# A change to a kernel

A Trainium2 kernel in raw Bass. Each change is traced through the code before it is run; then its result is given, and at the end why.

## The inputs

From the reference program:

~~~python
kernel_name = 'mk_decoder_preln_d1_seqx_r4_3ccc3a'
~~~

The reference program's inputs, by name, type and shape:

~~~text
x: float32 [16, 128, 1024]
ctx_4096: float32 [16, 128, 1024]
L0_attn_w_q_down: float32 [1024, 384]
L0_attn_w_q_up_nope: float32 [384, 4096]
L0_attn_w_q_up_rope: float32 [384, 2048]
L0_attn_w_kv_down: float32 [1024, 128]
L0_attn_w_k_rope: float32 [1024, 64]
L0_attn_w_uk: float32 [4096, 128]
L0_attn_w_uv: float32 [4096, 128]
L0_attn_w_out: float32 [4096, 1024]
L0_ffn_k0: bool [1024, 1024]
L0_ffn_s0: float32 []
L0_ffn_k1: bool [1024, 1024]
L0_ffn_s1: float32 []
L0_ffn_k2: bool [1024, 1024]
L0_ffn_s2: float32 []
~~~

## The kernel

This version passes the check below. Parts that the changes do not touch are left out, as marked.

~~~python
from contextlib import ExitStack
import numpy as np
import concourse.bass as bass
from concourse import mybir
F32 = mybir.dt.float32
F32R = mybir.dt.float32r
BF16 = mybir.dt.bfloat16
U8 = mybir.dt.uint8
I32 = mybir.dt.int32
ACT = mybir.ActivationFunctionType
ALU = mybir.AluOpType
AX_X = mybir.AxisListType.X
P = 128
BATCHES, SEQ, D = 16, 128, 1024
TOKENS = BATCHES * SEQ
KT = D // P
HEADS, QL, KVL, DN, DR, DV = 32, 384, 128, 128, 64, 128
QT = QL // P
HALF = DR // 2
QUAD = P // HALF
QUADS = HEADS // QUAD
PAIR = 2
PAIRS = HEADS // PAIR
CH = 512
CHUNKS = TOKENS // CH
BPC = CH // SEQ
GROUPS = 2
CPG = CHUNKS // GROUPS
BPG = BATCHES // GROUPS
# ... lines 30 to 32 left out
HEAD_W = QL + KVL + KVL + D
CQ_HI, CQ_LO = 0, QT * CH
KT_HI, KT_LO = 2 * QT * CH, 2 * QT * CH + CH
KV_HI, KV_LO = KT_LO + CH, KT_LO + 2 * CH
KR_HI, KR_LO = KT_LO + 3 * CH, KT_LO + 4 * CH
PACK = KR_LO + CH
def as_f32(ap):
    return ap.bitcast(F32)
# ... lines 41 to 44 left out
def project(nc, x, w_down, consts, tok_d):
    WC = 5 * P
    ctx = ExitStack()
    with ctx:
# ... lines 49 to 52 left out
        def sem(name):
            return ctx.enter_context(nc.semaphore(name))
# ... lines 55 to 57 left out
        ident = sb("pj_ident", [P, P])
# ... lines 59 to 76 left out
        w_in, const_in, x_in = sem("pj_w_in"), sem("pj_const_in"), sem("pj_x_in")
# ... lines 78 to 86 left out
        x_chunks = x.rearrange("(c b p) d -> c p b d", c=CHUNKS, p=P)
        block = ctx.enter_context(nc.Block())
        @block.sync
        def _(sp):
            sp.dma_start(ident[:], consts["ident"]).then_inc(const_in, 16)
            sp.dma_start(k_tab[:], consts["k_tab"]).then_inc(const_in, 16)
            sp.dma_start(xin[:], x_chunks[0]).then_inc(x_in, 16)
            sp.dma_start(w_raw[:], w_down).then_inc(w_in, 16)
            def store(c):
# ... lines 96 to 98 left out
                sp.dma_start(tok_d[c], as_f32(pack[:])).then_inc(stored, 16)
            with sp.Fori(0, CHUNKS - 1) as c:
                sp.wait_ge(hn_ready, BPC * (c + 1))
                sp.dma_start(xin[:], x_chunks[c + 1]).then_inc(x_in, 16)
                store(c)
            store(CHUNKS - 1)
            sp.wait_ge(stored, 16 * CHUNKS)
        @block.gpsimd
        def _(pool):
            pool.memset(as_f32(pack[DR:P, KR_LO:KR_LO + CH]), 0.0).then_inc(zeroed, 1)
        @block.scalar
        def _(act):
# ... lines 111 to 116 left out
            def chunk(c, last):
# ... lines 118 to 136 left out
                act.activation(pack[:, KV_HI:KV_HI + CH], kv_turned[:], ACT.Copy).then_inc(kv_hi, 1)
                act.wait_ge(rot_ready, c + 1)
                act.activation(pack[0:DR, KR_HI:KR_HI + CH], k_rot[:], ACT.Copy)
                act.activation(pack[DR:P, KR_HI:KR_HI + CH], k_rot[:], ACT.Copy).then_inc(kr_hi, 1)
# ... lines 141 to 144 left out
        def _(dve):
            def normalise(c):
# ... lines 147 to 163 left out
            dve.tensor_tensor(w_lo[:], w_raw[:], as_f32(w_hi[:]), ALU.subtract).then_inc(w_lo_done, 1)
            def chunk(c, last):
                for z in range(2 * BPC):
                    t, half = z // 2, z % 2
                    dve.wait_ge(turn_hi, 2 * BPC * c + z + 1)
                    at = (slice(None), slice(half * 4, half * 4 + 4), slice(t * P, (t + 1) * P))
                    dve.tensor_tensor(hT_lo[at], turned[z % 2][:].rearrange("p (k s) -> p k s", k=4),
                                      as_f32(hT_hi[at]), ALU.subtract).then_inc(turn_lo, 1)
# ... lines 172 to 184 left out
                dve.tensor_tensor(pack[:, KV_LO:KV_LO + CH], kv_turned[:],
                                  as_f32(pack[:, KV_HI:KV_HI + CH]), ALU.subtract).then_inc(kv_lo, 1)
# ... lines 187 to 192 left out
                dve.wait_ge(const_in, 32)
# ... lines 194 to 196 left out
                dve.tensor_tensor(k_rot[:], k_cos[:], k_sin[:], ALU.add).then_inc(rot_ready, 1)
                dve.wait_ge(rot_ready, c + 1)
                dve.wait_ge(kr_hi, c + 1)
                dve.tensor_tensor(pack[0:DR, KR_LO:KR_LO + CH], k_rot[:],
                                  as_f32(pack[0:DR, KR_HI:KR_HI + CH]), ALU.subtract).then_inc(kr_lo, 1)
# ... lines 202 to 205 left out
        def _(pe):
            pe.wait_ge(const_in, 32)
# ... lines 208 to 241 left out
def absorb(nc, w_heads, w_rope, wabs_d, wvo_d, wqr_d):
    ctx = ExitStack()
    with ctx:
        def sb(name, shape, dt=F32):
            return ctx.enter_context(nc.sbuf_tensor(name, shape, dt))
        def sem(name):
            return ctx.enter_context(nc.semaphore(name))
        UK, UV, OUT = QL, QL + KVL, QL + 2 * KVL
        raw = [sb(f"ab_raw{i}", [P, PAIR, HEAD_W]) for i in range(2)]
        hi = [sb(f"ab_hi{i}", [P, PAIR, HEAD_W], F32R) for i in range(2)]
        lo = [sb(f"ab_lo{i}", [P, PAIR, HEAD_W], F32R) for i in range(2)]
# ... lines 253 to 255 left out
        rope = sb("ab_rope", [P, 2, QT, 2, P], F32R)
# ... lines 257 to 259 left out
        rope_in, rope_hi, rope_lo, rope_out = (sem(f"ab_rope_{n}") for n in ("in", "hi", "lo", "out"))
# ... lines 261 to 267 left out
        def _(sp):
            with sp.Fori(0, QUADS) as q:
                sp.wait_ge(rope_lo, q)
# ... lines 271 to 275 left out
        def _(pool):
            with pool.Fori(0, QUADS) as q:
                pool.wait_ge(rope_lo, q + 1)
                pool.dma_start(wqr_d[q], as_f32(rope[:])).then_inc(rope_out, 16)
                for i in range(PPQ):
                    pool.wait_ge(abs_lo, PAIR * (PPQ * q + i + 1))
                    pool.dma_start(wabs_d[PPQ * q + i], as_f32(wabs[i][:])).then_inc(out_done[i], 16)
                    pool.wait_ge(vo_lo, 2 * PAIR * (PPQ * q + i + 1))
                    pool.dma_start(wvo_d[PPQ * q + i], as_f32(wvo[i][:])).then_inc(out_done[i], 16)
            pool.wait_ge(rope_out, 16 * QUADS)
            for i in range(PPQ):
                pool.wait_ge(out_done[i], 32 * QUADS)
        @block.scalar
        def _(act):
            with act.Fori(0, QUADS) as q:
                act.wait_ge(rope_in, 16 * (q + 1))
                act.wait_ge(rope_out, 16 * q)
                act.activation(rope[:, 0], rope_raw[:], ACT.Copy).then_inc(rope_hi, 1)
                for i in range(PPQ):
                    act.wait_ge(raw_in[i], 16 * (q + 1))
                    act.wait_ge(vo_ready, 2 * PAIR * PPQ * q)
                    act.activation(hi[i][:], raw[i][:], ACT.Copy).then_inc(split_hi, 1)
# ... lines 298 to 309 left out
        def _(dve):
            with dve.Fori(0, QUADS) as q:
                dve.wait_ge(rope_hi, q + 1)
                dve.tensor_tensor(rope[:, 1], rope_raw[:], as_f32(rope[:, 0]), ALU.subtract).then_inc(rope_lo, 1)
                for i in range(PPQ):
                    dve.wait_ge(split_hi, PPQ * q + i + 1)
                    dve.tensor_tensor(lo[i][:], raw[i][:], as_f32(hi[i][:]), ALU.subtract).then_inc(split_lo, 1)
                for i in range(PPQ):
                    for h in range(PAIR):
# ... lines 319 to 321 left out
                        dve.tensor_tensor(wabs[i][:, 1, :, cols], abs_bank[h][:],
                                          as_f32(wabs[i][:, 0, :, cols]), ALU.subtract).then_inc(abs_lo, 1)
                        for c in range(2):
                            cols = slice(c * CH, (c + 1) * CH)
                            dve.wait_ge(vo_hi, 2 * (PAIR * PPQ * q + n) + c + 1)
                            dve.tensor_tensor(wvo[i][:, 1, h, cols], vo_bank[2 * h + c][:],
                                              as_f32(wvo[i][:, 0, h, cols]), ALU.subtract).then_inc(vo_lo, 1)
        @block.tensor
        def _(pe):
            with pe.Fori(0, QUADS) as q:
                for i in range(PPQ):
                    pe.wait_ge(split_lo, PPQ * q + i + 1)
                    for h in range(PAIR):
# ... lines 335 to 341 left out
                        for k in range(QT):
                            ins = three_passes(pe, abs_bank[h][:, k, :],
                                               hi[i][:, h, k * P:(k + 1) * P], lo[i][:, h, k * P:(k + 1) * P],
                                               hi[i][:, h, UK:UV], lo[i][:, h, UK:UV], True, True)
                        ins.then_inc(abs_ready, 1)
                        for c in range(2):
                            cols = slice(OUT + c * CH, OUT + (c + 1) * CH)
                            ins = three_passes(pe, vo_bank[2 * h + c][:], hi[i][:, h, UV:OUT], lo[i][:, h, UV:OUT],
                                               hi[i][:, h, cols], lo[i][:, h, cols], True, True)
                            ins.then_inc(vo_ready, 1)
# ... lines 352 to 358 stand in the diff
            return ctx.enter_context(nc.sbuf_tensor(name, shape, dt))
        def bank(name):
            return ctx.enter_context(nc.psum_tensor(name, [P, CH], F32))
        def sem(name):
            return ctx.enter_context(nc.semaphore(name))
        tok = sb("at_tok", [P, CPG, PACK], F32R)
        acc = sb("at_acc", [P, BPG, D])
# ... lines 366 to 369 left out
        qrope = [sb(f"at_qrope{c}", [P, QUAD, CH], F32R) for c in range(CPG)]
# ... lines 371 to 380 left out
        ident = sb("at_ident", [P, P])
        ident_b = sb("at_ident_b", [P, P], BF16)
        mask = sb("at_mask", [P, SEQ])
        mask_b = sb("at_mask_b", [P, SEQ], BF16)
        cos = sb("at_cos", [P, SEQ])
        sin = sb("at_sin", [P, SEQ])
        qbank = [bank(f"at_qbank{i}") for i in range(2)]
# ... lines 388 to 394 stand in the diff
        qrope_in = [sem(f"at_qrope_in{c}") for c in range(CPG)]
        const_cast = sem("at_const_cast")
        ql_mm, ql_hi, ql_lo = sem("at_ql_mm"), sem("at_ql_hi"), sem("at_ql_lo")
        rope_mm, rope_cs, rope_sum = sem("at_rope_mm"), sem("at_rope_cs"), sem("at_rope_sum")
        rope_hi, rope_lo = sem("at_rope_hi"), sem("at_rope_lo")
        score_ready, max_ready, exp_ready = sem("at_score_ready"), sem("at_max_ready"), sem("at_exp_ready")
        rsum_ready, probs_ready = sem("at_rsum_ready"), sem("at_probs_ready")
        turn_ready, pT_hi_done, pT_lo_done = sem("at_turn_ready"), sem("at_pT_hi_done"), sem("at_pT_lo_done")
        value_ready, val_hi_done, val_lo_done = (sem(f"at_{n}") for n in ("value_ready", "val_hi_done", "val_lo_done"))
        out_ready = sem("at_out_ready")
        added = sem("at_added")
        def batch_cols(s, bl):
            b = 2 * (s % 2) + bl
# ... lines 408 to 507 stand in the diff
                          start=True, stop=False)
                for bl in range(2):
                    cols = batch_cols(s, bl)
                    def key(part):
                        return tok[:, c, part + cols.start:part + cols.stop]
                    for h in range(PAIR):
                        j = bl * PAIR + h
# ... lines 515 to 518 left out
                        pe.matmul(out, q_hi, key(KT_HI), start=False, stop=False)
                        pe.matmul(out, q_hi, key(KT_LO), start=False, stop=False)
                        pe.matmul(out, q_lo, key(KT_HI), start=False, stop=False)
                        pe.matmul(out, q_rope, key(KR_HI), start=False, stop=False)
                        ins = pe.matmul(out, q_rope, key(KR_LO), start=False, stop=last)
                ins.then_inc(score_ready, 1)
            def turn(m, s):
                pe.wait_ge(probs_ready, STEPS * m + s + 1)
# ... lines 527 to 534 stand in the diff
                    at = slice(bl * PAIR * SEQ, (bl + 1) * PAIR * SEQ)
                    ins = three_passes(pe, value[:, at], tok[:, c, KV_HI + cols.start:KV_HI + cols.stop],
                                       tok[:, c, KV_LO + cols.start:KV_LO + cols.stop],
                                       pT_hi[:, at], pT_lo[:, at], True, True)
                ins.then_inc(value_ready, 1)
            def output(m, s, bl):
                pair, _ = place(s)
                if bl == 0:
                    pe.wait_ge(val_lo_done, STEPS * m + s + 1)
                    pe.wait_ge(wvo_in[pair], 16 * (m + 1))
                for n in range(2):
                    pe.wait_ge(added, 4 * (STEPS * m + s) + 2 * bl + n + 1)
                    for h in range(PAIR):
                        at = slice((bl * PAIR + h) * SEQ, (bl * PAIR + h + 1) * SEQ)
                        cols = slice(n * CH, (n + 1) * CH)
                        ins = three_passes(pe, outb[n][:], val_hi[s % 2][:, at], val_lo[s % 2][:, at],
# ... lines 551 to 583 stand in the diff
            act.activation(ident_b[:], ident[:], ACT.Copy).then_inc(const_cast, 1)
            act.activation(mask_b[:], mask[:], ACT.Copy).then_inc(const_cast, 1)
# ... lines 586 to 597 stand in the diff
            def exps(m, s):
                i = s % 2
                act.wait_ge(max_ready, STEPS * m + s + 1)
                for j in range(PARTS):
                    ins = act.activation(probs[i][:, j, :], score[i][:, j * SEQ:(j + 1) * SEQ], ACT.Exp,
                                         bias=nmax[i][:, j:j + 1], accum_out=sums[i][:, j:j + 1])
                ins.then_inc(exp_ready, 1)
            def turn(m, s):
                act.wait_ge(turn_ready, STEPS * m + s + 1)
                act.activation(pT_hi[:], turned[:], ACT.Copy).then_inc(pT_hi_done, 1)
# ... lines 608 to 636 stand in the diff
                i = s % 2
# ... lines 638 to 665 stand in the diff
            dve.wait_ge(const_in, 64)
            def latent(m, u, h, n):
# ... lines 668 to 677 stand in the diff
                                             table[:].unsqueeze(1).to_broadcast([P, BPC, SEQ]), ALU.mult)
                times(0, 0, cos)
                times(1, 1, sin)
                times(2, 0, sin)
                times(3, 1, cos).then_inc(rope_cs, 1)
            def largest(m, s):
                i = s % 2
                dve.wait_ge(score_ready, STEPS * m + s + 1)
                dve.tensor_reduce(nmax[i][:], score[i][:].rearrange("p (j t) -> p j t", j=PARTS), AX_X, ALU.max,
                                  negate=True).then_inc(max_ready, 1)
            def recip(m, s):
                i = s % 2
                dve.wait_ge(exp_ready, STEPS * m + s + 1)
                dve.reciprocal(rsum[i][:], sums[i][:]).then_inc(rsum_ready, 1)
            def turn(m, s):
                dve.wait_ge(pT_hi_done, STEPS * m + s + 1)
                dve.tensor_tensor(pT_lo[:], turned[:], as_f32(pT_hi[:]), ALU.subtract).then_inc(pT_lo_done, 1)
            def values(m, s):
# ... lines 696 to 738 stand in the diff
    with ctx:
        def sb(name, shape, dt=F32):
            return ctx.enter_context(nc.sbuf_tensor(name, shape, dt))
        def many(n, name, shape, dt=F32):
            return [sb(f"{name}{i}", shape, dt) for i in range(n)]
        def banks(name, n=2):
            return [ctx.enter_context(nc.psum_tensor(f"{name}{i}", [P, CH], F32)) for i in range(n)]
        def sem(name):
            return ctx.enter_context(nc.semaphore(name))
# ... lines 748 to 766 left out
        ident = sb("cr_ident", [P, P])
        turned, score, out = banks("cr_turned"), banks("cr_score"), banks("cr_out")
        pT = banks("cr_pT", 1)[0]
        const_in, power_set = sem("cr_const_in"), sem("cr_power_set")
# ... lines 771 to 773 left out
        names = ("mv_done", "var_done", "rstd_done", "hn_ready", "turn_ready", "turn_hi", "turn_lo",
                 "ctx_hi_done", "ctx_lo_done", "score_ready", "max_ready", "exp_ready", "rtotal_ready", "pT_ready",
                 "pT_hi_done", "pT_lo_done", "out_ready")
        s = {n: sem(f"cr_{n}") for n in names}
        summed = sem("cr_summed")
        x1_b = x1_d.rearrange("(b p) d -> b p d", p=P)
        x2_b = x2_d.rearrange("(b p) d -> b p d", p=P)
        block = ctx.enter_context(nc.Block())
        def batches(eng, opening, turn):
            opening()
            with eng.Fori(0, BATCHES // SETS - 1) as n:
                for i in range(SETS):
                    turn(SETS * n + i, i, n, SETS)
            for i in range(SETS):
                turn(BATCHES - SETS + i, i, BATCHES // SETS - 1, SETS - 1 - i)
        @block.sync
        def _(sp):
            sp.sem_inc(x2_out[SETS - 1], 16)
            def load_x(b, i):
                sp.dma_start(xt[i][:], x1_b[b]).then_inc(x_in[i], 16)
            def load_context(b, i):
                sp.dma_start(ctx_raw[i][:], context[b]).then_inc(c_in[i], 16)
            def opening():
                load_x(0, 0)
                load_context(0, 0)
                sp.dma_start(ident[:], consts["ident"]).then_inc(const_in, 16)
                for b in range(1, SETS):
                    if b < SETS - 1:
                        load_x(b, b)
                    if b < 2:
                        load_context(b, b)
                for b in range(2, SETS):
                    sp.wait_ge(s["ctx_lo_done"], 2 * (b - 1))
                    load_context(b, b % 2)
            def turn(b, i, n, follow):
                if follow >= SETS - 1:
                    sp.wait_ge(x2_out[(i - 1) % SETS], 16 * (n + 1))
                    load_x(b + SETS - 1, (i - 1) % SETS)
                sp.wait_ge(summed, 2 * (b + 1) + 2)
                sp.dma_start(x2_b[b], xt[i][:]).then_inc(x2_out[i], 16)
                if follow >= SETS:
                    sp.wait_ge(s["ctx_lo_done"], 2 * (b + 3))
                    load_context(b + SETS, i % 2)
            batches(sp, opening, turn)
# ... lines 818 to 820 left out
        def _(pool):
            pool.memset(power[:], -0.5).then_inc(power_set, 1)
            pool.wait_ge(power_set, 1)
            def prepare(b, i):
                pool.wait_ge(s["var_done"], b + 1)
                pool.tensor_tensor(rstd[i % 2][:], var[i % 2][:], power[:], ALU.pow).then_inc(s["rstd_done"], 1)
                for part, (lo, hi) in enumerate(CUT):
# ... lines 828 to 830 left out
            def opening():
                prepare(0, 0)
                prepare(1, 1)
            def turn(b, i, n, follow):
                if follow >= 2:
                    prepare(b + 2, (i + 2) % SETS)
            batches(pool, opening, turn)
        @block.scalar
        def _(act):
# ... lines 840 to 849 left out
            def opening():
                cut(0, 0, 1)
                turn_hi(0, 0)
                cut(1, 1, 1)
            def turn(b, i, n, follow):
                act.wait_ge(s["max_ready"], b + 1)
                act.activation(probs[i % 2][:], score[i % 2][:, 0:SEQ], ACT.Exp, bias=nmax[i % 2][:, 0:1],
                               accum_out=total[i % 2][:, 0:1]).then_inc(s["exp_ready"], 1)
                if follow >= 1:
                    turn_hi(b + 1, (i + 1) % 2)
                act.wait_ge(s["pT_ready"], b + 1)
                act.activation(pT_hi[i % 2][:], pT[:, 0:SEQ], ACT.Copy).then_inc(s["pT_hi_done"], 1)
                if follow >= 2:
                    cut(b + 2, (i + 2) % SETS, 2 * n + i // 2 + 2)
            batches(act, opening, turn)
        @block.vector
        def _(dve):
            dve.sem_inc(summed, 2)
            def moments(b, i, n):
# ... lines 869 to 874 left out
                dve.tensor_scalar(var[i % 2][:], mv[i % 2][:, 1:2], EPS, None, ALU.add).then_inc(s["var_done"], 1)
            def normalise(b, i):
                dve.wait_ge(s["rstd_done"], b + 1)
                dve.tensor_scalar(hn[i % 2][:], xt[i][:], mv[i % 2][:, 0:1], rstd[i % 2][:, 0:1],
                                  ALU.subtract, ALU.mult).then_inc(s["hn_ready"], 1)
            def turn_lo(b, i):
                for half in range(2):
                    ks = slice(half * 4, half * 4 + 4)
                    dve.wait_ge(s["turn_hi"], 2 * b + half + 1)
                    dve.tensor_tensor(qT_lo[i][:, ks, :], turned[half][:].rearrange("p (k s) -> p k s", k=4),
                                      as_f32(qT_hi[i][:, ks, :]), ALU.subtract).then_inc(s["turn_lo"], 1)
            def largest(b, i):
                dve.wait_ge(s["score_ready"], b + 1)
                dve.tensor_reduce(nmax[i][:], score[i][:, 0:SEQ], AX_X, ALU.max, negate=True).then_inc(s["max_ready"], 1)
            def opening():
                moments(0, 0, 1)
                normalise(0, 0)
                moments(1, 1, 1)
                turn_lo(0, 0)
                normalise(1, 1)
                largest(0, 0)
            def turn(b, i, n, follow):
# ... lines 897 to 910 left out
                for c in range(2):
                    cols = slice(c * CH, (c + 1) * CH)
                    dve.wait_ge(s["out_ready"], 2 * b + c + 1)
                    dve.scalar_tensor_tensor(out=xt[i][:, cols], in0=out[c][:], scalar=rtotal[i % 2][:, 0:1],
                                             in1=xt[i][:, cols], op0=ALU.mult, op1=ALU.add).then_inc(summed, 1)
            batches(dve, opening, turn)
        @block.tensor
        def _(pe):
            pe.wait_ge(const_in, 16)
# ... lines 920 to 928 left out
            def scores(b, i):
                pe.wait_ge(s["turn_lo"], 2 * (b + 1))
                pe.wait_ge(s["ctx_lo_done"], 2 * b + 1)
                for k in range(KT):
                    cols = slice(D + k * P, D + (k + 1) * P)
                    ins = three_passes(pe, score[i % 2][:, 0:SEQ], qT_hi[i % 2][:, k, :], qT_lo[i % 2][:, k, :],
                                       ctx_hi[i][:, cols], ctx_lo[i][:, cols], k == 0, k == KT - 1)
                ins.then_inc(s["score_ready"], 1)
            def opening():
                turn_hn(0, 0, None)
                scores(0, 0)
            def turn(b, i, n, follow):
                if follow >= 1:
                    turn_hn(b + 1, (i + 1) % 2, 2 * b + 1)
                pe.wait_ge(s["exp_ready"], b + 1)
                pe.transpose(pT[:, 0:SEQ], probs[i % 2][:], ident[:]).then_inc(s["pT_ready"], 1)
                if follow >= 1:
                    scores(b + 1, (i + 1) % SETS)
                pe.wait_ge(s["pT_lo_done"], b + 1)
                pe.wait_ge(s["ctx_lo_done"], 2 * (b + 1))
                for c in range(2):
                    cols = slice(c * CH, (c + 1) * CH)
                    pe.wait_ge(summed, 2 * b + c + 1)
                    three_passes(pe, out[c][:], pT_hi[i % 2][:], pT_lo[i % 2][:], ctx_hi[i][:, cols],
                                 ctx_lo[i][:, cols], True, True).then_inc(s["out_ready"], 1)
            batches(pe, opening, turn)
def feed(nc, x2_d, signs, scales, consts, out_d):
# ... lines 956 to 958 left out
    with ctx:
# ... lines 960 to 963 left out
        def sem(name):
            return ctx.enter_context(nc.semaphore(name))
# ... lines 966 to 976 left out
        ident = sb("ff_ident", [P, P])
# ... lines 978 to 984 left out
        const_in, power_set = sem("ff_const_in"), sem("ff_power_set")
# ... lines 986 to 1002 left out
        def _(sp):
            sp.dma_start(xt[0][:], x2_c[0]).then_inc(x_in[0], 16)
            for to, name in ((ident, "ident"), (sign_mul, "sign_mul"), (sign_add, "sign_add")):
                sp.dma_start(to[:], consts[name]).then_inc(const_in, 16)
            sp.dma_start(scale[:], scales).then_inc(const_in, 16)
# ... lines 1008 to 1024 left out
            for i in range(2):
                sp.wait_ge(y_out[i], 16 * (CHUNKS // 2))
        @block.gpsimd
        def _(pool):
# ... lines 1029 to 1034 left out
            pool.wait_ge(const_in, 64)
# ... lines 1036 to 1042 left out
        def _(act):
            def turn(c, i, t):
                for half in range(2):
                    act.wait_ge(s["turn_ready"], 2 * BPC * c + 2 * t + half + 1)
                    act.activation(act_hi[i][:, half * 4:half * 4 + 4, t * P:(t + 1) * P],
                                   turned[half][:].rearrange("p (k s) -> p k s", k=4), ACT.Copy).then_inc(s["turn_hi"], 1)
            def hidden(c, i, layer):
                to = act_hi[1 - i] if layer == 0 else act_hi[i]
                for m in range(KT):
# ... lines 1052 to 1058 left out
                    act.activation(to[:, m, :], hid[:, m % 2, :], ACT.Copy).then_inc(s["hid_hi"], 1)
# ... lines 1060 to 1065 left out
            act.wait_ge(const_in, 64)
# ... lines 1067 to 1076 left out
        def _(dve):
            def moments(c, i, n):
# ... lines 1079 to 1087 left out
                dve.tensor_scalar(var[:], mv[:, :, 1], EPS, None, ALU.add).then_inc(s["var_done"], 1)
            def normalise(c, i, t):
                if t == 0:
                    dve.wait_ge(s["rstd_done"], c + 1)
                dve.tensor_scalar(hn[:, t % 2, :], xt[i][:, t, :], mv[:, t, 0:1], rstd[:, t:t + 1],
                                  ALU.subtract, ALU.mult).then_inc(s["hn_ready"], 1)
            def turn(c, i, t):
                for half in range(2):
                    at = (slice(None), slice(half * 4, half * 4 + 4), slice(t * P, (t + 1) * P))
                    dve.wait_ge(s["turn_hi"], 2 * BPC * c + 2 * t + half + 1)
                    dve.tensor_tensor(act_lo[i][at], turned[half][:].rearrange("p (k s) -> p k s", k=4),
                                      as_f32(act_hi[i][at]), ALU.subtract).then_inc(s["turn_lo"], 1)
            def hidden(c, i, layer):
                at = 1 - i if layer == 0 else i
# ... lines 1102 to 1137 left out
        def _(pe):
            def turn(c, i, t):
                pe.wait_ge(s["hn_ready"], BPC * c + t + 1)
                for half in range(2):
                    if t:
                        pe.wait_ge(s["turn_lo"], 2 * BPC * c + 2 * (t - 1) + half + 1)
                    for j in range(4):
                        k = half * 4 + j
                        ins = pe.transpose(turned[half][:, j * P:(j + 1) * P], hn[:, t % 2, k * P:(k + 1) * P], ident[:])
                    ins.then_inc(s["turn_ready"], 1)
            def hidden(c, i, layer):
                at = i if layer == 0 else 1 - i
# ... lines 1150 to 1187 left out
def build(nc, a, out):
    def scratch(name, shape):
        return nc.dram_tensor(name, shape, F32, kind="Internal").ap()
    tok_d = scratch("tok_d", [CHUNKS, P, PACK])
# ... lines 1192 to 1194 left out
    x1_d = scratch("x1_d", [TOKENS, D])
# ... lines 1196 to 1201 left out
def constants():
# ... lines 1203 to 1208 left out
    cos, sin = np.cos(angle).astype(np.float32), np.sin(angle).astype(np.float32)
# ... lines 1210 to 1212 left out
    return {
        "ident": np.eye(P, dtype=np.float32),
        "mask": np.where(np.tril(np.ones((SEQ, SEQ), bool)), 0, MASKED).astype(np.float32),
        "cos": np.tile(cos, (QUAD, 1)),
        "sin": np.tile(sin, (QUAD, 1)),
# ... lines 1218 to 1253 left out
~~~

## The check

Each version is built for the chip and then run in the instruction-level simulator with its race detector on. The run must end, and the outputs must be finite and agree with the reference within bounds. A version can fail by a data race, a semaphore race, a deadlock, NaN or inf, wrong values, a read of memory that it has not written, or a refusal by the build. The simulator fills memory that was never written with NaN and refuses most reads of bytes that still belong to an earlier tile.

## Change 1, to the kernel above

~~~diff
--- before.py
+++ after.py
@@ -352,7 +352,8 @@
 def attend(nc, x, tok_d, wabs_d, wvo_d, wqr_d, consts, x1_d):
     STEPS, UNITS, ROPES = 8, 4, CPG
     PARTS = 2 * PAIR
-    USE = [0, 1, 2, 3, 4, 7, 8, 11]
+    ROPE_CHUNK = {2: 0, 4: 1}
+    USE = [0, 1, 2, 5, 6, 9, 10, 11]
     ctx = ExitStack()
     with ctx:
         def sb(name, shape, dt=F32):
@@ -388,7 +389,9 @@
         score = [bank(f"at_score{i}") for i in range(2)]
         turned, value = bank("at_turned"), bank("at_value")
         outb = [bank(f"at_out{i}") for i in range(2)]
-        const_in, tok_in, acc_in, x1_out = (sem(f"at_{n}") for n in ("const_in", "tok_in", "acc_in", "x1_out"))
+        const_in = sem("at_const_in")
+        cq_in, key_in, kv_in, acc_in, x1_out = ([sem(f"at_{n}{c}") for c in range(CPG)]
+                                                for n in ("cq_in", "key_in", "kv_in", "acc_in", "x1_out"))
         wabs_in = [sem(f"at_wabs_in{i}") for i in range(2)]
         wvo_in = [sem(f"at_wvo_in{i}") for i in range(2)]
         wqr_in = sem("at_wqr_in")
@@ -408,100 +411,151 @@
             return slice(b * SEQ, (b + 1) * SEQ)
         def place(s):
             return (s // 2) // CPG % 2, (s // 2) % CPG
-        def slots(one_slot, m, ahead):
-            for s in range(STEPS):
-                one_slot(m, s, STEPS * (1 + ahead))
-        x_groups = x.rearrange("(g b p) d -> g p b d", g=GROUPS, p=P)
-        x1_groups = x1_d.rearrange("(g b p) d -> g p b d", g=GROUPS, p=P)
-        tok_groups = tok_d.rearrange("(g c) p n -> g p c n", g=GROUPS)
+        x_chunks = x.rearrange("(c b p) d -> c p b d", c=CHUNKS, p=P)
+        x1_chunks = x1_d.rearrange("(c b p) d -> c p b d", c=CHUNKS, p=P)
         block = ctx.enter_context(nc.Block())
-        def groups(eng, opening, quad, closing=None):
-            with eng.Fori(0, GROUPS) as g:
-                opening(g)
+        def quads(eng, opening, slot):
+            opening()
+            for g in range(GROUPS):
                 with eng.Fori(0, QUADS - 1) as q:
-                    quad(g * QUADS + q, q, 1)
-                quad(g * QUADS + (QUADS - 1), QUADS - 1, 0)
-                if closing:
-                    closing(g)
+                    for s in range(STEPS):
+                        slot(g * QUADS + q, s, 2 * STEPS, lambda k: g)
+                for s in range(STEPS):
+                    slot(g * QUADS + QUADS - 1, s, 2 * STEPS if g < GROUPS - 1 else STEPS, lambda k: g + k // STEPS)
         @block.sync
         def _(sp):
-            for to, name in ((ident, "ident"), (mask, "mask"), (cos, "cos"), (sin, "sin")):
-                sp.dma_start(to[:], consts[name]).then_inc(const_in, 16)
             def load_wabs(i, q):
                 sp.dma_start(as_f32(wabs[i][:]), wabs_d[2 * q + i]).then_inc(wabs_in[i], 16)
             def load_wvo(i, q):
                 sp.dma_start(as_f32(wvo[i][:]), wvo_d[2 * q + i]).then_inc(wvo_in[i], 16)
             def load_wqr(q):
                 sp.dma_start(as_f32(wqr[:]), wqr_d[q]).then_inc(wqr_in, 16)
+            def load_tokens(g, c, lo, hi, done):
+                sp.dma_start(as_f32(tok[:, c, lo:hi]), tok_d[CPG * g + c][:, lo:hi]).then_inc(done[c], 16)
+            def load_queries(g, c):
+                load_tokens(g, c, CQ_HI, KT_HI, cq_in)
+            def load_keys(g, c):
+                load_tokens(g, c, KT_HI, KV_HI, key_in)
+                load_tokens(g, c, KR_HI, PACK, key_in)
+            def load_values(g, c):
+                load_tokens(g, c, KV_HI, KR_HI, kv_in)
+            def load_x(g, c):
+                sp.dma_start(acc[:, BPC * c:BPC * (c + 1), :], x_chunks[CPG * g + c]).then_inc(acc_in[c], 16)
+            def store_x1(g, c):
+                sp.dma_start(x1_chunks[CPG * g + c], acc[:, BPC * c:BPC * (c + 1), :]).then_inc(x1_out[c], 16)
             def relayout(m, c):
                 sp.wait_ge(rope_lo, 2 * (ROPES * m + c + 1))
                 for h in range(QUAD):
                     for j in range(4):
                         sp.dma_start(as_f32(qrope[c][j * HALF:(j + 1) * HALF, h, :]),
                                      as_f32(rope_parts[h * HALF:(h + 1) * HALF, j, :])).then_inc(qrope_in[c], 16)
-            def opening(g):
-                sp.wait_ge(out_ready, 4 * STEPS * QUADS * g)
-                load_wqr(0)
-                sp.dma_start(as_f32(tok[:]), tok_groups[g]).then_inc(tok_in, 16)
-                load_wabs(0, 0)
-                sp.wait_ge(x1_out, 16 * g)
-                sp.dma_start(acc[:], x_groups[g]).then_inc(acc_in, 16)
-                load_wvo(0, 0)
-                load_wabs(1, 0)
-                load_wvo(1, 0)
-                for c in range(ROPES):
-                    relayout(g * QUADS, c)
-            def quad(m, q, ahead):
-                if not ahead:
-                    return
+            def quad(m, q1, q2, switch):
                 sp.wait_ge(ql_mm, PAIR * (UNITS * m + 2))
-                load_wabs(0, q + 1)
-                sp.wait_ge(rope_mm, ROPES * (m + 1))
-                load_wqr(q + 1)
+                load_wabs(0, q1)
+                if switch:
+                    sp.wait_ge(ql_mm, PAIR * (UNITS * m + 3))
+                    load_queries(switch, 0)
+                    sp.wait_ge(score_ready, STEPS * m + 6)
+                    load_keys(switch, 0)
                 sp.wait_ge(ql_mm, PAIR * (UNITS * m + 4))
-                load_wabs(1, q + 1)
+                load_wabs(1, q1)
+                if switch:
+                    load_queries(switch, 1)
                 sp.wait_ge(out_ready, 4 * (STEPS * m + 4))
-                load_wvo(0, q + 1)
-                for c in range(ROPES):
-                    relayout(m + 1, c)
+                load_wvo(0, q1)
+                sp.wait_ge(score_ready, STEPS * m + 6)
+                relayout(m + 1, 0)
+                if switch:
+                    sp.wait_ge(value_ready, STEPS * m + 6)
+                    load_values(switch, 0)
+                if q2 is not None:
+                    sp.wait_ge(rope_mm, ROPES * (m + 2))
+                    load_wqr(q2)
+                sp.wait_ge(score_ready, STEPS * m + 8)
+                if switch:
+                    load_keys(switch, 1)
+                relayout(m + 1, 1)
+                if switch:
+                    sp.wait_ge(added, 4 * (STEPS * m + 6) + 2)
+                    store_x1(switch - 1, 0)
+                    sp.wait_ge(value_ready, STEPS * m + 8)
+                    load_values(switch, 1)
+                    sp.wait_ge(x1_out[0], 16 * switch)
+                    load_x(switch, 0)
                 sp.wait_ge(out_ready, 4 * STEPS * (m + 1))
-                load_wvo(1, q + 1)
-            def closing(g):
-                sp.wait_ge(added, 4 * STEPS * QUADS * (g + 1) + 2)
-                sp.dma_start(x1_groups[g], acc[:]).then_inc(x1_out, 16)
-            groups(sp, opening, quad, closing)
-            sp.wait_ge(x1_out, 16 * GROUPS)
+                load_wvo(1, q1)
+                if switch:
+                    sp.wait_ge(added, 4 * (STEPS * m + 8) + 2)
+                    store_x1(switch - 1, 1)
+                    sp.wait_ge(x1_out[1], 16 * switch)
+                    load_x(switch, 1)
+            load_wqr(0)
+            load_queries(0, 0)
+            for to, name in ((ident, "ident"), (mask, "mask"), (cos, "cos"), (sin, "sin")):
+                sp.dma_start(to[:], consts[name]).then_inc(const_in, 16)
+            load_wabs(0, 0)
+            load_queries(0, 1)
+            load_keys(0, 0)
+            relayout(0, 0)
+            load_values(0, 0)
+            sp.wait_ge(rope_mm, ROPES)
+            load_wqr(1)
+            relayout(0, 1)
+            load_wvo(0, 0)
+            load_x(0, 0)
+            load_wabs(1, 0)
+            load_keys(0, 1)
+            load_values(0, 1)
+            load_x(0, 1)
+            load_wvo(1, 0)
+            for g in range(GROUPS):
+                more = g < GROUPS - 1
+                with sp.Fori(0, QUADS - 2) as q:
+                    quad(g * QUADS + q, q + 1, q + 2, None)
+                quad(g * QUADS + QUADS - 2, QUADS - 1, 0 if more else None, None)
+                if more:
+                    quad(g * QUADS + QUADS - 1, 0, 1, g + 1)
+            for c in range(CPG):
+                sp.wait_ge(added, 4 * (STEPS * (GROUPS * QUADS - 1) + 6 + 2 * c) + 2)
+                store_x1(GROUPS - 1, c)
+            for c in range(CPG):
+                sp.wait_ge(x1_out[c], 16 * GROUPS)
         @block.tensor
         def _(pe):
             pe.wait_ge(const_cast, 2)
-            def latent(m, u, h, n, ropes, after_rope):
+            def latent(m, u, h, g, n, ropes, latents):
                 pair, c = place(2 * u)
-                before = PAIR * (m * UNITS + u) + h
                 if h == 0:
+                    pe.wait_ge(cq_in[c], 16 * (g + 1))
                     pe.wait_ge(wabs_in[pair], 16 * (m + u // UNITS + 1))
                 pe.wait_ge(rope_cs, ropes)
-                pe.wait_ge(ql_lo, before if after_rope else before - 1)
+                if latents is not None:
+                    pe.wait_ge(ql_lo, latents)
                 cols = slice(h * P, (h + 1) * P)
                 for k in range(QT):
                     ins = three_passes(pe, qbank[n % 2][:], wabs[pair][:, 0, k, cols], wabs[pair][:, 1, k, cols],
                                        tok[:, c, CQ_HI + k * CH:CQ_HI + (k + 1) * CH],
                                        tok[:, c, CQ_LO + k * CH:CQ_LO + (k + 1) * CH], k == 0, k == QT - 1)
                 ins.then_inc(ql_mm, 1)
-            def rope(m, c, n, latents):
+            def rope(m, c, g, n, ropes, latents):
+                pe.wait_ge(cq_in[c], 16 * (g + 1))
                 pe.wait_ge(wqr_in, 16 * (m + 1))
-                pe.wait_ge(rope_cs, ROPES * m + c)
-                pe.wait_ge(ql_lo, latents)
+                if ropes is not None:
+                    pe.wait_ge(rope_cs, ropes)
+                if latents is not None:
+                    pe.wait_ge(ql_lo, latents)
                 for half in range(2):
                     for k in range(QT):
                         ins = three_passes(pe, qbank[(n + half) % 2][:], wqr[:, 0, k, half], wqr[:, 1, k, half],
                                            tok[:, c, CQ_HI + k * CH:CQ_HI + (k + 1) * CH],
                                            tok[:, c, CQ_LO + k * CH:CQ_LO + (k + 1) * CH], k == 0, k == QT - 1)
                 ins.then_inc(rope_mm, 1)
-            def scores(m, s):
+            def scores(m, s, g):
                 pair, c = place(s)
                 u = s // 2
                 pe.wait_ge(ql_lo, PAIR * (UNITS * m + u + 1))
                 if pair == 0 and s % 2 == 0:
+                    pe.wait_ge(key_in[c], 2 * 16 * (g + 1))
                     pe.wait_ge(qrope_in[c], 16 * 16 * (m + s // STEPS + 1))
                 sc = score[s % 2]
                 pe.matmul(sc[:], ident_b[:], mask_b[:].unsqueeze(1).to_broadcast([P, PARTS, SEQ]),
@@ -527,8 +581,9 @@
                 for j in range(PARTS):
                     ins = pe.transpose(turned[:, j * SEQ:(j + 1) * SEQ], probs[s % 2][:, j, :], ident[:])
                 ins.then_inc(turn_ready, 1)
-            def values(m, s):
+            def values(m, s, g):
                 _, c = place(s)
+                pe.wait_ge(kv_in[c], 16 * (g + 1))
                 pe.wait_ge(pT_lo_done, STEPS * m + s + 1)
                 for bl in range(2):
                     cols = batch_cols(s, bl)
@@ -551,33 +606,34 @@
                                            wvo[pair][:, 0, h, cols], wvo[pair][:, 1, h, cols],
                                            h == 0, h == PAIR - 1)
                     ins.then_inc(out_ready, 1)
-            def opening(g):
-                m = g * QUADS
-                pe.wait_ge(tok_in, 16 * (g + 1))
-                rope(m, 0, 0, PAIR * UNITS * m)
+            def opening():
+                rope(0, 0, 0, 0, None, None)
                 for u in range(2):
                     for h in range(PAIR):
-                        latent(m, u, h, PAIR * u + h, ROPES * m + 1, u + h == 0)
-                rope(m, 1, 0, PAIR * (UNITS * m + 2))
-                scores(m, 0)
-                scores(m, 1)
-                turn(m, 0)
-                values(m, 0)
-            def slot(m, s, end):
+                        n = PAIR * u + h
+                        latent(0, u, h, 0, n, 1, n - 1 if n > 1 else None)
+                rope(0, 1, 0, 0, 1, 2 * PAIR)
+                scores(0, 0, 0)
+                scores(0, 1, 0)
+                turn(0, 0)
+                values(0, 0, 0)
+            def slot(m, s, end, of):
                 if s + 1 < end:
                     turn(m, s + 1)
                 if s + 2 < end:
-                    scores(m, s + 2)
+                    scores(m, s + 2, of(s + 2))
                 output(m, s, 0)
+                u = s // 2 + 2
+                latents = PAIR * (UNITS * m + u) + s % 2
+                if u < end // 2:
+                    latent(m, u, s % 2, of(2 * u), USE[s], ROPES * (m + 1) + (s > 2) + (s > 4), latents)
                 if s + 1 < end:
-                    values(m, s + 1)
+                    values(m, s + 1, of(s + 1))
                 output(m, s, 1)
-                if s // 2 + 2 < end // 2:
-                    ropes = ROPES * (m + 1) + (s > 4) + (s > 6)
-                    latent(m, s // 2 + 2, s % 2, USE[s], ropes, s in (0, 5, 7))
-                    if s in (4, 6):
-                        rope(m + 1, (s - 4) // 2, USE[s] + 1, PAIR * (UNITS * m + 2) + s + 1)
-            groups(pe, opening, lambda m, q, ahead: slots(slot, m, ahead))
+                if s in ROPE_CHUNK and end > STEPS:
+                    c = ROPE_CHUNK[s]
+                    rope(m + 1, c, of(STEPS), USE[s] + 1, ROPES * (m + 1) + c, latents + 1)
+            quads(pe, opening, slot)
         @block.scalar
         def _(act):
             act.wait_ge(const_in, 64)
@@ -586,12 +642,10 @@
             def latent(m, u, h, n):
                 act.wait_ge(ql_mm, PAIR * (UNITS * m + u) + h + 1)
                 act.activation(qlat[u % 2][:, 0, h, :], qbank[n % 2][:], ACT.Copy).then_inc(ql_hi, 1)
-            def rope(m, c):
+            def rope(m, c, moved):
                 at = ROPES * m + c
-                if c == 0:
-                    act.wait_ge(qrope_in[1], 256 * m)
-                else:
-                    act.wait_ge(qrope_in[0], 256 * (m + 1))
+                if moved is not None:
+                    act.wait_ge(qrope_in[1 - c], moved)
                 for half in range(2):
                     act.wait_ge(rope_sum, 2 * at + half + 1)
                     act.activation(rope_parts[:, half, :], rope_tmp[:, 2 * half, :], ACT.Copy).then_inc(rope_hi, 1)
@@ -608,29 +662,29 @@
             def values(m, s):
                 act.wait_ge(value_ready, STEPS * m + s + 1)
                 act.activation(val_hi[s % 2][:], value[:], ACT.Copy).then_inc(val_hi_done, 1)
-            def opening(g):
-                m = g * QUADS
-                rope(m, 0)
+            def opening():
+                rope(0, 0, None)
                 for u in range(2):
                     for h in range(PAIR):
-                        latent(m, u, h, PAIR * u + h)
-                rope(m, 1)
-                exps(m, 0)
-                exps(m, 1)
-                turn(m, 0)
-                values(m, 0)
-            def slot(m, s, end):
+                        latent(0, u, h, PAIR * u + h)
+                rope(0, 1, 256)
+                exps(0, 0)
+                exps(0, 1)
+                turn(0, 0)
+                values(0, 0)
+            def slot(m, s, end, of):
                 if s + 1 < end:
                     turn(m, s + 1)
                 if s + 2 < end:
                     exps(m, s + 2)
+                if s // 2 + 2 < end // 2:
+                    latent(m, s // 2 + 2, s % 2, USE[s])
                 if s + 1 < end:
                     values(m, s + 1)
-                if s // 2 + 2 < end // 2:
-                    latent(m, s // 2 + 2, s % 2, USE[s])
-                    if s in (4, 6):
-                        rope(m + 1, (s - 4) // 2)
-            groups(act, opening, lambda m, q, ahead: slots(slot, m, ahead))
+                if s - 1 in ROPE_CHUNK and end > STEPS:
+                    c = ROPE_CHUNK[s - 1]
+                    rope(m + 1, c, 256 * (m + 1 + c))
+            quads(act, opening, slot)
         @block.gpsimd
         def _(pool):
             def normalise(m, s):
@@ -638,28 +692,33 @@
                 pool.wait_ge(rsum_ready, STEPS * m + s + 1)
                 pool.tensor_tensor(probs[i][:], probs[i][:], rsum[i][:].unsqueeze(2).to_broadcast([P, PARTS, SEQ]),
                                    ALU.mult).then_inc(probs_ready, 1)
-            def rope(m, c):
+            def rope_sums(m, c):
                 at = ROPES * m + c
                 pool.wait_ge(rope_cs, at + 1)
                 for half, op in ((0, ALU.subtract), (1, ALU.add)):
                     pool.tensor_tensor(rope_tmp[:, 2 * half, :], rope_tmp[:, 2 * half, :],
                                        rope_tmp[:, 2 * half + 1, :], op).then_inc(rope_sum, 1)
+            def rope_low(m, c):
+                at = ROPES * m + c
                 for half in range(2):
                     pool.wait_ge(rope_hi, 2 * at + half + 1)
                     pool.tensor_tensor(rope_parts[:, 2 + half, :], rope_tmp[:, 2 * half, :],
                                        as_f32(rope_parts[:, half, :]), ALU.subtract).then_inc(rope_lo, 1)
-            def opening(g):
-                m = g * QUADS
-                rope(m, 0)
-                rope(m, 1)
-                normalise(m, 0)
-                normalise(m, 1)
-            def slot(m, s, end):
+            def opening():
+                for c in range(ROPES):
+                    rope_sums(0, c)
+                    rope_low(0, c)
+                normalise(0, 0)
+                normalise(0, 1)
+            def slot(m, s, end, of):
+                finish = s - 1 in ROPE_CHUNK and end > STEPS
+                if finish:
+                    rope_sums(m + 1, ROPE_CHUNK[s - 1])
                 if s + 2 < end:
                     normalise(m, s + 2)
-                if s in (4, 6) and s + 2 < end and end > STEPS:
-                    rope(m + 1, (s - 4) // 2)
-            groups(pool, opening, lambda m, q, ahead: slots(slot, m, ahead))
+                if finish:
+                    rope_low(m + 1, ROPE_CHUNK[s - 1])
+            quads(pool, opening, slot)
         @block.vector
         def _(dve):
             dve.sem_inc(added, 2)
@@ -668,10 +727,10 @@
                 dve.wait_ge(ql_hi, PAIR * (UNITS * m + u) + h + 1)
                 dve.tensor_tensor(qlat[u % 2][:, 1, h, :], qbank[n % 2][:], as_f32(qlat[u % 2][:, 0, h, :]),
                                   ALU.subtract).then_inc(ql_lo, 1)
-            def rope(m, c, n):
-                at = ROPES * m + c
-                dve.wait_ge(rope_mm, at + 1)
-                dve.wait_ge(rope_lo, 2 * at)
+            def rope(m, c, n, used):
+                dve.wait_ge(rope_mm, ROPES * m + c + 1)
+                if used is not None:
+                    dve.wait_ge(rope_lo, used)
                 def times(out, half, table):
                     return dve.tensor_tensor(rope_tmp[:, out, :].rearrange("p (b s) -> p b s", b=BPC),
                                              qbank[(n + half) % 2][:].rearrange("p (b s) -> p b s", b=BPC),
@@ -696,43 +755,44 @@
                 dve.wait_ge(val_hi_done, STEPS * m + s + 1)
                 dve.tensor_tensor(val_lo[s % 2][:], value[:], as_f32(val_hi[s % 2][:]),
                                   ALU.subtract).then_inc(val_lo_done, 1)
-            def add(m, s, bl, n):
+            def add(m, s, bl, n, g):
                 _, c = place(s)
+                if bl == 0 and n == 0:
+                    dve.wait_ge(acc_in[c], 16 * (g + 1))
                 at = acc[:, BPC * c + 2 * (s % 2) + bl, n * CH:(n + 1) * CH]
                 dve.wait_ge(out_ready, 4 * (STEPS * m + s) + 2 * bl + n + 1)
                 dve.tensor_tensor(at, outb[n][:], at, ALU.add).then_inc(added, 1)
-            def opening(g):
-                m = g * QUADS
-                rope(m, 0, 0)
+            def opening():
+                rope(0, 0, 0, None)
                 for u in range(2):
                     for h in range(PAIR):
-                        latent(m, u, h, PAIR * u + h)
-                rope(m, 1, 0)
-                largest(m, 0)
-                largest(m, 1)
-                recip(m, 0)
-                recip(m, 1)
-                turn(m, 0)
-                dve.wait_ge(acc_in, 16 * (g + 1))
-                values(m, 0)
-            def slot(m, s, end):
+                        latent(0, u, h, PAIR * u + h)
+                rope(0, 1, 0, 2)
+                largest(0, 0)
+                largest(0, 1)
+                recip(0, 0)
+                recip(0, 1)
+                turn(0, 0)
+                values(0, 0)
+            def slot(m, s, end, of):
                 if s + 1 < end:
                     turn(m, s + 1)
                 if s + 2 < end:
                     largest(m, s + 2)
-                add(m, s, 0, 0)
+                add(m, s, 0, 0, of(s))
                 if s + 2 < end:
                     recip(m, s + 2)
-                add(m, s, 0, 1)
+                add(m, s, 0, 1, of(s))
+                if s // 2 + 2 < end // 2:
+                    latent(m, s // 2 + 2, s % 2, USE[s])
                 if s + 1 < end:
                     values(m, s + 1)
-                add(m, s, 1, 0)
-                add(m, s, 1, 1)
-                if s // 2 + 2 < end // 2:
-                    latent(m, s // 2 + 2, s % 2, USE[s])
-                    if s in (4, 6):
-                        rope(m + 1, (s - 4) // 2, USE[s] + 1)
-            groups(dve, opening, lambda m, q, ahead: slots(slot, m, ahead))
+                add(m, s, 1, 0, of(s))
+                add(m, s, 1, 1, of(s))
+                if s in ROPE_CHUNK and end > STEPS:
+                    c = ROPE_CHUNK[s]
+                    rope(m + 1, c, USE[s] + 1, 2 * (ROPES * (m + 1) + c))
+            quads(dve, opening, slot)
 def cross(nc, x1_d, context, consts, x2_d):
     SETS = 4
     ctx = ExitStack()
~~~

### Trace

1. The diff, hunk by hunk.
- Hunk 1 adds `ROPE_CHUNK = {2: 0, 4: 1}` and changes `USE`, whose parity picks `qbank`.
- Hunk 2 splits `tok_in` into `cq_in`, `key_in` and `kv_in`, and makes `acc_in` and `x1_out` per chunk.
- Hunk 3 replaces `groups` by `quads`: one opening, then slots running across the group change. It rewrites the sync program (slices of `tok`, halves of `acc`, `wabs`, `wvo`, `wqr`, `qrope`) and PE's `latent`, `rope` and `scores`.
- Hunk 4 has `values` wait on `kv_in`.
- Hunk 5 rewrites PE's opening and slot: latent moves before `values`, ropes move to slots 2 and 4.
- Hunks 6 and 7 do the same for ACT, with ropes one slot later.
- Hunk 8 splits Pool's rope into `rope_sums` and `rope_low`.
- Hunks 9 and 10 change DVE's waits on `rope_lo` and `acc_in`, and its slot order.

2. Ranges of `tok`. Queries are [0, KT_HI), keys [KT_HI, KV_HI) plus [KR_HI, PACK), values [KV_HI, KR_HI). From the constants, KV_HI = KT_LO+CH and KR_HI = KT_LO+3*CH, so the pieces tile PACK exactly. `load_keys` makes two increments of 16 per group and `scores` waits `2 * 16 * (g + 1)`. Two DMAs share a semaphore, but only the full 32 is awaited, and the next pair is issued after `score_ready`. The Trainium skill page "DMA: Bandwidth & Descriptors" says the full count means the data has landed; that holds here.

3. Opening. PE `rope(0, 0, 0, 0, None, None)` fills banks 0 and 1. Latents n = 0..3 wait `rope_cs` 1. n = 2 reuses bank 0 and waits `ql_lo` 1; n = 3 reuses bank 1 and waits 2. `rope(0, 1, 0, 0, 1, 2 * PAIR)` waits for all four. The sync queue issues wqr, queries 0, constants, wabs 0, queries 1 and keys 0 before `relayout(0, 0)` waits `rope_lo` 2, so PE, DVE, Pool and ACT can reach that count. ACT's `rope(0, 1, 256)` waits for 16 DMAs times 16 = 256 on `qrope_in[0]`. No cycle appears.

4. Banks in slots. `USE` mod 2 is 0,1,0,1,0,1,0,1. Rope at s = 2 uses n = 3 (banks 1 then 0); at s = 4, n = 7 (the same). Latent at slot s has index 8m + 4 + s. The wait `latents` = 2*(4m + s//2 + 2) + s%2 equals that index, so every earlier latent has been evacuated. For s = 2, rope waits 8m+7, which includes the latent just issued. `rope_cs` for the rope is 2(m+1)+c, all earlier ropes. DVE uses the same n. Ordered.

5. Could `rope_tmp` or `rope_parts` be overwritten early? DVE waits `rope_lo` at 2*(2(m+1)+c), so Pool's previous reads have finished. ACT waits `qrope_in[1 - c]` at 256*(m+1+c): c = 0 needs relayout(m, 1), c = 1 needs relayout(m+1, 0). Pool writes parts 2 and 3 only after `rope_hi`. Safe.

6. Group switch, m = 7. Queries 0 are reloaded after `ql_mm` 2*(28+3) = 62, when latents u = 2 are done, and rope(8, 0) at s = 2 waits `cq_in[0]` 32. Keys 0 wait `score_ready` 62, which covers s = 5, the last chunk-0 reader. Values 0 wait `value_ready` 62. The store of `acc` chunk 0 waits `added` 4*62+2, and the initial `dve.sem_inc(added, 2)` accounts for the 2. `load_x` follows `x1_out[0]` 16. DVE's add for m = 8 waits `acc_in[0]` 32. PE scores(8) in slot 6 needs keys 0 and relayout(8, 0), both issued earlier in the sync queue. The lambdas over `g` are called at once, so late binding does no harm.

7. wqr counts. Loads 0 and 1 come at the start; quad(m) loads the one for m+2 after `rope_mm` 2(m+2). `quad(6, 7, 0, None)` loads m = 8, `quad(7, 0, 1, 1)` loads m = 9, and `quad(14, 7, None, None)` loads none. Sixteen loads serve m = 0..15.

8. Middle trip, wait on `rope_cs` by the latents. The argument is `ROPES * (m + 1) + (s > 2) + (s > 4)`. For m = 3: s = 0..2 wait 8, s = 3, 4 wait 9, s = 5..7 wait 10. Ropes (4, 0) and (4, 1) are issued in slots 2 and 4, so each count has a producer earlier in PE's stream.

9. Last trip. With GROUPS = 2 and QUADS = 8, m = 15 has g = 1, and `2 * STEPS if g < GROUPS - 1 else STEPS` gives end = 8. Which latents run? `u = s // 2 + 2` must be below `end // 2` = 4, so s = 0..3 run. Which ropes run? `if s in ROPE_CHUNK and end > STEPS` is false throughout, on PE and on DVE alike. At s = 3 the latent (u = 3, h = 1) still gets ropes = 2*16 + 1 + 0 = 33.

10. Total of `rope_cs`: its increment is `times(3, 1, cos).then_inc(rope_cs, 1)`, once per DVE rope. The opening gives 2. Slots of m = 0..14 give 2 each, 30 in all: m = 0..6 and 8..14 in the loops (end = 16), and m = 7 with end = 16. The sum is 32. `pe.wait_ge(rope_cs, ropes)` in `latent` is unconditional, so 33 is never reached. The removed expression was `(s > 4) + (s > 6)`, zero for every s < 4, so it never asked for the missing rope.

11. Consequence. PE stops in slot 3 of m = 15 before that latent. ACT waits `ql_mm` for it, DVE waits in turn, and sync waits `added` 4*(8*15+6)+2 for the store. No other engine increments `rope_cs`. The loops before this point are bounded and met no earlier fault in steps 2 to 8.

12. Weighing. Data ordering, bank reuse and group-switch reloads close on printed waits. One fault remains and is certain on every schedule: in the last quad's slot 3, PE waits for a 33rd rope when only 32 exist. The forecast is a deadlock.

Verdict before the run: it deadlocks (chance of passing: 3 in 100).

### Result

The version deadlocked.

~~~text
DeadlockException: Deadlock detected!
simulate(): machine quiescent with 25 timeline(s) still parked — deadlock:
  core 0 I-1418: parked on SemWait { wait: SyncWait { sync_type: semaphore, id: 182, ant_name: Some("at_added"), wait_mode: sem_ge_imm, wait_value: Some(506), wait_reg: None }, receive_overhead_ns: 0 }
  core 0 I-4147: parked on SemWait { wait: SyncWait { sync_type: semaphore, id: 166, ant_name: Some("at_rope_cs"), wait_mode: sem_ge_imm, wait_value: Some(33), wait_reg: None }, receive_overhead_ns: 12 }
  core 0 I-4925: parked on SemWait { wait: SyncWait { sync_type: semaphore, id: 162, ant_name: Some("at_ql_mm"), wait_mode: sem_ge_imm, wait_value: Some(128), wait_reg: None }, receive_overhead_ns: 8 }
  core 0 I-5161: parked on SemWait { wait: SyncWait { sync_type: semaphore, id: 173, ant_name: Some("at_rsum_ready"), wait_mode: sem_ge_imm, wait_value: Some(127), wait_reg: None }, receive_overhead_ns: 35 }
[cut]
~~~

## Trying a fix

Steps 9 and 10 found this fault. PE's wait of `at_rope_cs` for 33 is the latent at s = 3 of m = 15, after 32 ropes. ACT's `at_ql_mm` 128 awaits that latent, and sync's `at_added` 506 awaits the chunk-0 adds.

~~~diff
--- before.py
+++ after.py
@@ -627,5 +627,6 @@
                 latents = PAIR * (UNITS * m + u) + s % 2
                 if u < end // 2:
-                    latent(m, u, s % 2, of(2 * u), USE[s], ROPES * (m + 1) + (s > 2) + (s > 4), latents)
+                    ropes = ROPES * (m + 1) + ((s > 2) + (s > 4) if end > STEPS else 0)
+                    latent(m, u, s % 2, of(2 * u), USE[s], ropes, latents)
                 if s + 1 < end:
                     values(m, s + 1, of(s + 1))
~~~

The two extra terms now count a rope only under `end > STEPS`, the condition that issues it, so m = 15 asks for 32. Every other quad keeps its counts, and no new rope touches a bank in the last quad. The final adds reach 514, which covers the sync waits 506 and 514. The remaining risk is a race in the stretch that the deadlock hid, or one not reported before it; the printed waits show none. Chance of passing: 93 in 100.

The patched version passed the check.

The run confirms the cure: the last quad's latent now asks for a count that the ropes reach, and the check passes. It also covers the stretch of m = 15 that the deadlock had hidden, in the simulator only, since the patched version was not run on a chip. No order is added and no overlap is given up, because quads with `end > STEPS` keep their counts. The rope calls in the slots already carry that guard.

## Why change 1 failed

A wait for a count above the total of all increments never ends, so in every trip where the wait still runs, its count may include only producers that are issued. The old terms needed no guard: they stayed zero in every slot where the last quad still runs a latent. Dropping the term is sound, since no missing rope uses a bank there. A chip would hang too; the Trainium skill page "Debugging Trainium Hangs" lists unsatisfiable semaphore waits as a cause.

The trace in hindsight. Steps 9 and 10 decided it, by running the last quad with `end` = 8 and comparing the total of the increments with the wait. Step 10 also rightly saw why the removed expression had kept the passing kernel safe, and step 11 named the ACT and sync waits that the message then printed. The deadlock alone did not test the data ordering argued in steps 2 to 7 to the end of the program. The patched version ran to its end with that ordering untouched, and its pass agrees with those steps.

To carry over. When a software-pipelined schedule moves a producer to other slots, and the slot-dependent terms of a wait's count move with it, evaluate that wait in the final trip, where the producer is switched off but the waiting instruction still runs, and compare it with the total of all increments.
